# A change to a kernel

A Trainium2 kernel in Tile. Each change is traced through the code before it is run; then its result is given, and at the end why.

## The inputs

The reference program's inputs, by name, type and shape:

~~~text
x: float32 [1, 256, 512]
ctx_1024: float32 [1, 25088, 512]
L0_xattn_Wq: float32 [128, 512]
L0_xattn_bq: float32 [128]
L0_xattn_Wk: float32 [128, 512]
L0_xattn_bk: float32 [128]
L0_xattn_Wv: float32 [512, 512]
L0_xattn_bv: float32 [512]
L0_attn_W_kv_down: float32 [512, 128]
L0_attn_W_k_up: float32 [128, 512]
L0_attn_W_v_up: float32 [128, 512]
L0_attn_W_q: float32 [512, 512]
L0_attn_W_q_rope: float32 [512, 32]
L0_attn_W_k_rope: float32 [128, 32]
L0_attn_W_o: float32 [512, 512]
L0_ffn_gate_w: float32 [8, 512]
L0_ffn_wg: float32 [8, 512, 128]
L0_ffn_wu: float32 [8, 512, 128]
L0_ffn_wd: float32 [8, 128, 512]
~~~

## The kernel

This version passes the check below.

~~~python
import math
from contextlib import ExitStack
import concourse.bass as bass
import concourse.tile as tile
from concourse import mybir
from concourse._compat import with_exitstack
F32 = mybir.dt.float32
FPR = mybir.dt.float32r
BF16 = mybir.dt.bfloat16
AF = mybir.ActivationFunctionType
ALU = mybir.AluOpType
PSUM = bass.MemoryType.PSUM
P = 128
EPS = 1e-5
NEG = -1e30
SPIN = 9
@with_exitstack
def perceiver_block_kernel(
    es: ExitStack,
    tc: tile.TileContext,
    x: bass.AP,
    ctx: bass.AP,
    ctxT: bass.AP,
    wqT: bass.AP,
    wkT: bass.AP,
    wvT: bass.AP,
    bq: bass.AP,
    bk: bass.AP,
    bv: bass.AP,
    wkq: bass.AP,
    wkup: bass.AP,
    wvup: bass.AP,
    wqa: bass.AP,
    wkr: bass.AP,
    wo: bass.AP,
    gate: bass.AP,
    wg: bass.AP,
    wu: bass.AP,
    wd: bass.AP,
    consts: bass.AP,
    out: bass.AP,
):
    nc = tc.nc
    NG = ctxT.shape[0]
    cp = es.enter_context(tc.tile_pool(name="cp", bufs=1))
    w8 = es.enter_context(tc.tile_pool(name="w8", bufs=6))
    b2 = es.enter_context(tc.tile_pool(name="b2", bufs=2, space=PSUM))
    b1 = es.enter_context(tc.tile_pool(name="b1", bufs=2, space=PSUM))
    cc = es.enter_context(tc.tile_pool(name="cc", bufs=2, space=PSUM))
    def psum2():
        return b2.tile([P, 1024], F32, tag="b2", name="b2t")
    def psum1():
        return b1.tile([P, 512], F32, tag="b1", name="b1t")
    def psumc():
        return cc.tile([P, 512], F32, tag="cc", name="cct")
    def mm3(ps, pairs, first=True, last=True):
        n = 3 * len(pairs)
        i = 0
        for sh, sl, mh, ml in pairs:
            for w, m in ((sh, mh), (sl, mh), (sh, ml)):
                nc.tensor.matmul(ps, lhsT=w, rhs=m, start=first and i == 0, stop=last and i == n - 1)
                i += 1
    def mm_hi(ps, pairs):
        for i, (sh, sl, mh, ml) in enumerate(pairs):
            nc.tensor.matmul(ps, lhsT=sh, rhs=mh, start=i == 0, stop=False)
            nc.tensor.matmul(ps, lhsT=sh, rhs=ml, start=False, stop=False)
    def mm_lo(ps, pairs):
        for i, (sh, sl, mh, ml) in enumerate(pairs):
            nc.tensor.matmul(ps, lhsT=sl, rhs=mh, start=False, stop=i == len(pairs) - 1)
    main = ExitStack()
    mp = main.enter_context(tc.tile_pool(name="mp", bufs=1))
    raw = main.enter_context(tc.tile_pool(name="raw", bufs=2))
    spl = main.enter_context(tc.tile_pool(name="spl", bufs=3))
    zp = main.enter_context(tc.tile_pool(name="zp", bufs=2))
    xs = cp.tile([P, 2, 512], F32, name="xs")
    con = cp.tile([P, 768], F32, name="con")
    wk = mp.tile([P, 4, 128], F32, name="wk")
    wq = mp.tile([P, 4, 128], F32, name="wq")
    bqt = cp.tile([P, 1], F32, name="bqt")
    bkt = cp.tile([P, 1], F32, name="bkt")
    bvb = cp.tile([P, 512], F32, name="bvb")
    gw = cp.tile([P, 4, 8], F32, name="gw")
    ctxv = ctx.rearrange("(g p j) d -> g p j d", p=P, j=4)
    RT, RN, ST, SN, KP, K, Z = {}, {}, {}, {}, {}, {}, {}
    def load_t(g, part=None):
        if g < NG:
            if g not in RT:
                RT[g] = raw.tile([P, 4, 512], F32, tag="xT", name="xT")
            c = slice(0, 4) if part is None else slice(part, part + 1)
            nc.sync.dma_start(RT[g][:, c, :], ctxT[g][:, c, :])
    def load_n(g, parts=1):
        if 0 <= g < NG:
            b = raw.tile([P, 4, 512], F32, tag="xN", name="xN")
            for i in range(0, 4, 4 // parts):
                c = slice(i, i + 4 // parts)
                nc.sync.dma_start(b[:, c, :], ctxv[g][:, c, :])
            RN[g] = b
    xv = x.rearrange("(t p) d -> p t d", p=P)
    nc.sync.dma_start(wk[:, 0, :], wkT[:, 0, :])
    load_t(0, 0)
    nc.sync.dma_start(wk[:, 1:4, :], wkT[:, 1:4, :])
    nc.sync.dma_start(xs[:, 0, :], xv[:, 0, :])
    nc.sync.dma_start(xs[:, 1, :], xv[:, 1, :])
    for c in range(1, 4):
        load_t(0, c)
    nc.sync.dma_start(con[:, 0:P], consts[:, 0:P])
    nc.sync.dma_start(wq, wqT)
    nc.sync.dma_start(bkt, bk.rearrange("(p o) -> p o", o=1))
    nc.sync.dma_start(bqt, bq.rearrange("(p o) -> p o", o=1))
    for c in range(4):
        load_t(1, c)
    load_n(0, 2)
    load_t(2)
    load_n(1)
    load_t(3)
    ident = con[:, 0:128]
    tabq = con[:, 128:384]
    tabk = con[:, 384:640]
    cmask = con[:, 640:768]
    mh = cp.tile([P, 1], F32, name="mh")
    nc.gpsimd.memset(mh, -0.5)
    ones = cp.tile([P, 1], F32, name="ones")
    nc.gpsimd.memset(ones, 1.0)
    warm = cp.tile([P, 1], F32, name="warm")
    nc.scalar.activation(warm, ones, AF.Sigmoid)
    idle = mp.tile([P, 512], BF16, tag="stage", name="idle", bufs=2)
    nc.vector.memset(idle, 0.0)
    spin = psum2()
    for _ in range(SPIN):
        nc.tensor.matmul(spin[:, 0:512], lhsT=idle[:, 0:P], rhs=idle, start=True, stop=True)
    zacc = mp.tile([P, 4, 256], F32, name="zacc")
    nc.gpsimd.memset(zacc, 0.0)
    def row_stats(t):
        s6 = cp.tile([P, 6], F32, name="s6", bufs=2)
        mv = cp.tile([P, 2], F32, name="mv", bufs=2)
        rs = cp.tile([P, 1], F32, name="rs", bufs=2)
        nc.vector.bn_stats(s6, xs[:, t, :])
        nc.vector.bn_aggr(mv, s6)
        nc.vector.tensor_scalar_add(rs, mv[:, 1:2], EPS)
        nc.gpsimd.tensor_tensor(rs, rs, mh, ALU.pow)
        return mv, rs
    def normalize(dst, t, mv, rs):
        nc.vector.tensor_scalar(dst, xs[:, t, :], mv[:, 0:1], rs, ALU.subtract, ALU.mult)
    def layer_norm(dst, t):
        normalize(dst, t, *row_stats(t))
    def transposed(src, bank=psum1):
        ps = bank()
        for c in range(4):
            nc.tensor.transpose(ps[:, c * P : (c + 1) * P], src[:, c * P : (c + 1) * P], ident)
        return ps.rearrange("p (c q) -> p c q", c=4)
    def split(h, l, a):
        nc.scalar.copy(h, a)
        nc.vector.tensor_tensor(l, a, h.bitcast(F32), ALU.subtract)
    def half_tiles(nm):
        return [[spl.tile([P, 2, 512], FPR, tag=n + nm, name=n + nm) for n in "hl"] for _ in range(2)]
    def split_t(g, part=None):
        if g < NG:
            a = RT[g]
            if g not in ST:
                ST[g] = half_tiles("T")
            if part is None:
                for i, (h, l) in enumerate(ST[g]):
                    split(h, l, a[:, 2 * i : 2 * i + 2, :])
            else:
                h, l = ST[g][part // 2]
                split(h[:, part % 2, :], l[:, part % 2, :], a[:, part, :])
    def split_n(g, part=None):
        if 0 <= g < NG:
            b = RN[g]
            if g not in SN:
                SN[g] = half_tiles("N")
            for i in range(2) if part is None else (part,):
                h, l = SN[g][i]
                split(h, l, b[:, 2 * i : 2 * i + 2, :])
    def keys_product(g, cs):
        if g not in KP:
            KP[g] = psum1()
        mm3(KP[g], [(wkh[:, c, :], wkl[:, c, :], *(m[:, c % 2, :] for m in ST[g][c // 2])) for c in cs],
            first=cs[0] == 0, last=cs[-1] == 3)
    def keys_out(g):
        ps = KP.pop(g)
        kh = zp.tile([P, 512], FPR, name="kh")
        kl = zp.tile([P, 512], FPR, name="kl")
        nc.scalar.activation(kh, ps, AF.Identity, bias=bkt)
        nc.vector.scalar_tensor_tensor(kl, ps, bkt, kh.bitcast(F32), ALU.add, ALU.subtract)
        K[g] = (kh, kl)
    def keys(g):
        if g < NG:
            keys_product(g, range(4))
            keys_out(g)
    zscale = 1.0 / math.sqrt(128.0)
    def scores_product(g):
        kh, kl = K.pop(g)
        ps = psum2().rearrange("p (j q) -> p j q", j=4)
        for j in range(4):
            s = slice(j * P, (j + 1) * P)
            mm3(ps[:, j, :], [(kh[:, s], kl[:, s], qh, ql)])
        return ps
    def scores_out(g, ps, parts=1):
        zh = zp.tile([P, 4, 256], FPR, name="zh")
        z = zp.tile([P, 4, 256], F32, tag="z", name="z", bufs=1)
        zl = zp.tile([P, 4, 256], FPR, name="zl")
        for i in range(0, 4, 4 // parts):
            c = slice(i, i + 4 // parts)
            nc.scalar.activation(zh[:, c], ps[:, c], AF.Sigmoid, scale=zscale)
            nc.scalar.activation(z[:, c], ps[:, c], AF.Sigmoid, scale=zscale)
            nc.vector.tensor_tensor(zl[:, c], z[:, c], zh.bitcast(F32)[:, c], ALU.subtract)
        nc.gpsimd.tensor_tensor(zacc, zacc, z, ALU.add)
        if g == NG - 1:
            nc.scalar.activation(warm, z[:, 0, 0:1], AF.Exp)
        Z[g] = (zh, zl)
    def scores(g):
        if 0 <= g < NG:
            scores_out(g, scores_product(g))
    def mix(g, qs=(0, 1), js=range(4)):
        zh, zl = Z[g]
        for j in js:
            h, l = (m[:, j % 2, :] for m in SN[g][j // 2])
            for q in qs:
                s = slice(q * P, (q + 1) * P)
                mm3(ups[q], [(zh[:, j, s], zl[:, j, s], h, l)],
                    first=g == 0 and j == 0, last=g == NG - 1 and j == 3)
    def weight(pool, shape, src, name, tag=None):
        h = pool.tile(shape, FPR, tag=tag or name + "h", name=name + "h")
        l = pool.tile(shape, FPR, tag=tag or name + "l", name=name + "l")
        cut = shape[1] if len(shape) == 2 else 1024 // shape[2]
        def step(s):
            f = src[:, s]
            a = mp.tile([P, 1024], F32, tag="stage", name="stage", bufs=2)
            n = math.prod(f.shape[1:])
            a = a[:, :n]
            if len(shape) == 3:
                a = a.rearrange("p (c n) -> p c n", n=shape[2])
            nc.sync.dma_start(a, f)
            nc.gpsimd.tensor_copy(h[:, s], a)
            nc.gpsimd.tensor_tensor(l[:, s], a, h.bitcast(F32)[:, s], ALU.subtract)
        return h, l, [lambda i=i: step(slice(i, min(shape[1], i + cut))) for i in range(0, shape[1], cut)]
    wv_h, wv_l, st_wv = weight(w8, [P, 4, 512], wvT, "wv", "w8")
    wqa_h, wqa_l, st_wqa = weight(w8, [P, 4, 512], wqa, "wqa", "w8")
    wo_h, wo_l, st_wo = weight(w8, [P, 4, 512], wo, "wo", "w8")
    wkq_h, wkq_l, st_wkq = weight(cp, [P, 4, 256], wkq, "wkq")
    kup_h, kup_l, st_kup = weight(cp, [P, 512], wkup, "kup")
    vup_h, vup_l, st_vup = weight(cp, [P, 512], wvup, "vup")
    wkr_h, wkr_l, st_wkr = weight(cp, [P, 128], wkr, "wkr")
    side = []
    for st in (st_wv, st_wkq, st_kup, st_vup, st_wkr, st_wqa, st_wo):
        side += st
    side.append(lambda: nc.sync.dma_start(bvb, bv.partition_broadcast(P)))
    side.append(lambda: nc.sync.dma_start(gw, gate))
    side.append(lambda: nc.sync.dma_start(con[:, P:], consts[:, P:]))
    ordered = ExitStack()
    ordered.enter_context(tc.manual_schedule())
    wkh = mp.tile([P, 4, 128], FPR, name="wkh")
    wkl = mp.tile([P, 4, 128], FPR, name="wkl")
    xn = zp.tile([P, 2, 512], F32, tag="z", name="xn", bufs=1)
    xnT = zp.tile([P, 4, 256], F32, tag="zh", name="xnT")
    split(wkh[:, 0, :], wkl[:, 0, :], wk[:, 0, :])
    split_t(0, 0)
    keys_product(0, (0,))
    split(wkh[:, 1:4, :], wkl[:, 1:4, :], wk[:, 1:4, :])
    st = [row_stats(t) for t in range(2)]
    split_t(0, 1)
    keys_product(0, (1,))
    for t in range(2):
        normalize(xn[:, t, :], t, *st[t])
    pt = [transposed(xn[:, t, :], psumc) for t in range(2)]
    split_t(0, 2)
    split_t(0, 3)
    for t in range(2):
        nc.scalar.copy(xnT[:, :, t * P : (t + 1) * P], pt[t])
    keys_product(0, (2, 3))
    qps = psumc()[:, :256]
    for c in range(4):
        nc.tensor.matmul(qps, lhsT=wq[:, c, :], rhs=xnT[:, c, :], start=c == 0, stop=c == 3)
    split_t(1, 0)
    keys_out(0)
    split_t(1, 1)
    qh = mp.tile([P, 256], FPR, name="qh")
    ql = mp.tile([P, 256], FPR, name="ql")
    nc.scalar.activation(qh, qps, AF.Identity, bias=bqt)
    nc.vector.scalar_tensor_tensor(ql, qps, bqt, qh.bitcast(F32), ALU.add, ALU.subtract)
    keys_product(1, (0, 1))
    split_t(1, 2)
    split_t(1, 3)
    ps = scores_product(0)
    split_n(0, 0)
    scores_out(0, ps, 2)
    keys_product(1, (2, 3))
    keys_out(1)
    split_n(0, 1)
    ups = [psumc() for _ in range(2)]
    split_t(2)
    mix(0)
    for i in range(2, NG + 1):
        if i > 2:
            load_t(i + 1)
        load_n(i)
        split_t(i + 1)
        keys(i)
        scores(i - 1)
        split_n(i - 1)
        if 2 < i < NG:
            mix(i - 2)
        if i >= 6:
            for _ in range(-(-len(side) // max(1, NG - 2 - i))):
                if side:
                    side.pop(0)()
    assert not side
    us = zp.tile([P, 2, 512], F32, tag="z", name="us", bufs=1)
    uh = mp.tile([P, 4, 256], FPR, tag="stage", name="uh", bufs=2)
    ul = mp.tile([P, 4, 256], FPR, tag="stage", name="ul", bufs=2)
    def rows(t):
        return slice(t * P, (t + 1) * P)
    def hi_lo(h, l, ps):
        nc.scalar.copy(h, ps)
        nc.vector.tensor_tensor(l, ps, h.bitcast(F32), ALU.subtract)
    def product(t, lhs_h, lhs_l, w_h, w_l, cs, ps):
        mm3(ps, [(lhs_h[:, c, rows(t)], lhs_l[:, c, rows(t)], w_h[:, c, :], w_l[:, c, :]) for c in cs],
            first=cs[0] == 0, last=cs[-1] == 3)
    def add_rows(t, ps):
        nc.vector.tensor_tensor(xs[:, t, :], ps, xs[:, t, :], ALU.add)
    mix(NG - 2, (0,))
    mix(NG - 2, (1,), (0, 1))
    mix(NG - 1, (0,))
    zrow = zp.tile([P, 256], F32, tag="kh", name="zrow")
    nc.vector.reduce_sum(zrow, zacc.rearrange("p j q -> p q j"), axis=mybir.AxisListType.X)
    nc.scalar.copy(us[:, 0, :], ups[0])
    mix(NG - 2, (1,), (2, 3))
    hi_lo(uh[:, :, rows(0)], ul[:, :, rows(0)], transposed(us[:, 0, :]))
    zps = psum2()
    zsum = cp.tile([P, 2], F32, name="zsum")
    for t in range(2):
        nc.tensor.matmul(zps[:, t : t + 1], lhsT=zrow[:, rows(t)], rhs=ones, start=True, stop=True)
    nc.vector.tensor_copy(zsum, zps[:, 0:2])
    for t in range(2):
        nc.vector.scalar_tensor_tensor(xs[:, t, :], bvb, zsum[:, t : t + 1], xs[:, t, :], ALU.mult, ALU.add)
    mix(NG - 1, (1,))
    nc.scalar.copy(us[:, 1, :], ups[1])
    x1 = [psumc() for _ in range(2)]
    product(0, uh, ul, wv_h, wv_l, (0, 1), x1[0])
    ut = transposed(us[:, 1, :])
    product(0, uh, ul, wv_h, wv_l, (2, 3), x1[0])
    hi_lo(uh[:, :, rows(1)], ul[:, :, rows(1)], ut)
    product(1, uh, ul, wv_h, wv_l, range(4), x1[1])
    add_rows(0, x1[0])
    main.close()
    fp = es.enter_context(tc.tile_pool(name="fp", bufs=1))
    wg_h = fp.tile([P, 4, 1024], FPR, name="wgh")
    wg_l = fp.tile([P, 4, 1024], FPR, name="wgl")
    wu_f = [w8.tile([P, 2, 1024], F32, tag="w8", name=f"wuf{k}") for k in range(2)]
    nxh = [fp.tile([P, 4, P], FPR, name=f"nxh{t}") for t in range(2)]
    nxl = [fp.tile([P, 4, P], FPR, name=f"nxl{t}") for t in range(2)]
    at = ExitStack()
    ap = at.enter_context(tc.tile_pool(name="ap", bufs=1))
    aq = at.enter_context(tc.tile_pool(name="aq", bufs=2))
    kd = [[ap.tile([P, 4, 256], FPR, name=f"kd{n}{c}") for c in range(4)] for n in "hl"]
    zero = ap.tile([P, 1, 1], F32, name="zero")
    nc.vector.memset(zero, 0.0)
    def clear(n, c, eng):
        eng(kd[n][c], zero.to_broadcast([P, 4, 256]))
    stage = []
    def wg_load(c):
        a = aq.tile([P, 1024], F32, tag="e", name="wgs")
        nc.sync.dma_start(a, wg[:, c, :])
        stage.append(a)
    def wg_hi(c):
        nc.scalar.copy(wg_h[:, c, :], stage[c])
    def wg_lo(c):
        for i in range(2):
            s = slice(i * 512, (i + 1) * 512)
            nc.gpsimd.tensor_tensor(wg_l[:, c, s], stage[c][:, s], wg_h.bitcast(F32)[:, c, s], ALU.subtract)
    wg_load(0)
    wg_load(1)
    nat = [ap.tile([P, 768], F32, tag=f"nat{t}", name=f"nat{t}") for t in range(2)]
    qth = ap.tile([P, 4, 256], FPR, name="qth")
    qtl = ap.tile([P, 4, 256], FPR, name="qtl")
    cqh = ap.tile([P, 2, 256], FPR, name="cqh")
    cql = ap.tile([P, 2, 256], FPR, name="cql")
    v = ap.tile([P, 2, 512], F32, name="v")
    xn = [aq.tile([P, 512], F32, tag="xn", name="xn") for _ in range(2)]
    xh = [aq.tile([P, 4, P], FPR, tag="xh", name="xh") for _ in range(2)]
    xl = [aq.tile([P, 4, P], FPR, tag="xl", name="xl") for _ in range(2)]
    ckh, ckl = cqh[:, 0, :], cql[:, 0, :]
    qrh, qrl = cqh[:, 1, :], cql[:, 1, :]
    def terms(t, w_h, w_l):
        return [(xh[t][:, c, :], xl[t][:, c, :], w_h[:, c, :], w_l[:, c, :]) for c in range(4)]
    def natural(t, ps):
        nc.scalar.copy(nat[t][:, 512:640], ps[:, 512:640])
        nc.vector.tensor_tensor(nat[t][:, 640:768], ps[:, 640:768], tabq[:, rows(t)], ALU.mult)
        nc.scalar.copy(nat[t][:, 0:512], ps[:, 0:512])
    def turn_ck(t):
        ps = psum1()[:, :256]
        for c in range(2):
            nc.tensor.transpose(ps[:, rows(c)], nat[t][:, 512 + c * P : 512 + (c + 1) * P], ident)
        return ps.rearrange("p (c q) -> p c q", c=2)
    def values(t):
        ps = psumc()
        mm3(ps, [(ckh[:, rows(t)], ckl[:, rows(t)], vup_h, vup_l)])
        return ps
    s0 = row_stats(0)
    for c in range(2):
        clear(0, c, nc.scalar.copy)
        clear(1, c, nc.scalar.copy)
    normalize(xn[0], 0, *s0)
    pt0 = transposed(xn[0])
    nc.scalar.copy(xh[0], pt0)
    add_rows(1, x1[1])
    s1 = row_stats(1)
    nc.vector.tensor_tensor(xl[0], pt0, xh[0].bitcast(F32), ALU.subtract)
    wg_hi(0)
    wg_hi(1)
    pq0 = psum2()
    tk, tq = terms(0, wkq_h, wkq_l), terms(0, wqa_h, wqa_l)
    mm_hi(pq0[:, 512:768], tk)
    mm_hi(pq0[:, 0:512], tq)
    normalize(xn[1], 1, *s1)
    wg_lo(0)
    wg_lo(1)
    wg_load(2)
    wg_load(3)
    pt1 = transposed(xn[1])
    mm_lo(pq0[:, 512:768], tk)
    mm_lo(pq0[:, 0:512], tq)
    hi_lo(xh[1], xl[1], pt1)
    natural(0, pq0)
    clear(0, 2, nc.vector.tensor_copy)
    pq1 = psum2()
    tk, tq = terms(1, wkq_h, wkq_l), terms(1, wqa_h, wqa_l)
    mm_hi(pq1[:, 512:768], tk)
    mm_hi(pq1[:, 0:512], tq)
    tc0 = turn_ck(0)
    tq0 = transposed(nat[0])
    mm_lo(pq1[:, 512:768], tk)
    mm_lo(pq1[:, 0:512], tq)
    hi_lo(cqh[:, :, rows(0)], cql[:, :, rows(0)], tc0)
    hi_lo(qth[:, :, rows(0)], qtl[:, :, rows(0)], tq0)
    natural(1, pq1)
    v0 = values(0)
    tc1 = turn_ck(1)
    tq1 = transposed(nat[1])
    hi_lo(cqh[:, :, rows(1)], cql[:, :, rows(1)], tc1)
    pr = psumc()[:, :256]
    mm3(pr, [(wkr_h, wkr_l, ckh, ckl)])
    krf = aq.tile([P, 256], F32, tag="rb", name="krf")
    krh = ap.tile([P, 256], FPR, name="krh")
    krl = ap.tile([P, 256], FPR, name="krl")
    nc.vector.tensor_tensor(krf, pr, tabk, ALU.mult)
    nc.scalar.copy(krh, krf)
    nc.vector.tensor_tensor(krl, krf, krh.bitcast(F32), ALU.subtract)
    pk = psum2().rearrange("p (c k) -> p c k", c=4)
    def k_chunk(c):
        s = slice(c * P, (c + 1) * P)
        mm3(pk[:, c, :], [(kup_h[:, s], kup_l[:, s], ckh, ckl)])
    def k_blocks(c):
        kh, kl = kd[0][c], kd[1][c]
        parts = [slice(32 * j, 32 * (j + 1)) for j in range(4)]
        for j, r in enumerate(parts):
            nc.scalar.copy(kh[r, j, :], pk[r, c, :])
        for j, r in enumerate(parts):
            nc.vector.tensor_tensor(kl[r, j, :], pk[r, c, :], kh.bitcast(F32)[r, j, :], ALU.subtract)
    k_chunk(0)
    k_chunk(1)
    k_blocks(0)
    rm = ap.tile([P, 2, 256], F32, name="rm")
    ps = psum1()
    for t in range(2):
        mm3(ps[:, t * 256 : (t + 1) * 256], [(qrh[:, rows(t)], qrl[:, rows(t)], krh, krl)])
    nc.vector.tensor_tensor(rm[:, 0, 0:P], ps[:, 0:P], cmask, ALU.add)
    nc.vector.tensor_tensor(rm[:, 1, P : 2 * P], ps[:, 256 + P : 512], cmask, ALU.add)
    nc.vector.tensor_copy(rm[:, 1, 0:P], ps[:, 256 : 256 + P])
    k_chunk(2)
    k_chunk(3)
    k_blocks(1)
    hi_lo(qth[:, :, rows(1)], qtl[:, :, rows(1)], tq1)
    nc.scalar.copy(v[:, 0, :], v0)
    clear(1, 2, nc.scalar.copy)
    clear(0, 3, nc.vector.tensor_copy)
    clear(1, 3, nc.scalar.copy)
    k_blocks(2)
    k_blocks(3)
    v1 = values(1)
    nc.scalar.copy(v[:, 1, :], v1)
    wg_hi(2)
    wg_hi(3)
    wg_lo(2)
    wg_lo(3)
    for k in range(2):
        nc.sync.dma_start(wu_f[k], wu[:, 2 * k : 2 * k + 2, :])
    ath = ap.tile([P, 4, 256], FPR, tag="nat0", name="ath")
    atl = ap.tile([P, 4, 256], FPR, tag="nat1", name="atl")
    class Unit:
        def __init__(self, c, t):
            self.c, self.t, self.w = c, t, (t + 1) * P
        def scores(self):
            c, t, w = self.c, self.t, self.w
            ps = psum2()
            pv = ps[:, : 4 * w].rearrange("p (h k) -> p h k", h=4)
            kh, kl = kd[0][c], kd[1][c]
            for b in range(t + 1):
                hs = slice(0, 4) if t == 0 else slice(2 * b, 2 * b + 2)
                mm3(pv[:, hs, :], [(qth[:, c, rows(t)], qtl[:, c, rows(t)], kh[:, hs, :w], kl[:, hs, :w])])
            self.e = aq.tile([P, 4, 256], F32, tag="e", name="e")
            self.nb = aq.tile([P, 4], F32, name="nb", bufs=3)
            for h in range(4):
                nc.vector.tensor_tensor_reduce(self.e[:, h, :w], pv[:, h, :], rm[:, t, :w], -0.125, 3e38,
                                               ALU.add, ALU.min, self.nb[:, h : h + 1])
        def exp(self):
            e, w = self.e, self.w
            self.sums = aq.tile([P, 4], F32, name="sums", bufs=3)
            for h in range(4):
                nc.scalar.activation(e[:, h, :w], e[:, h, :w], AF.Exp, bias=self.nb[:, h : h + 1], scale=-1.0,
                                     accum_out=self.sums[:, h : h + 1])
        def invert(self):
            self.ri = aq.tile([P, 128], F32, name="ri")
            nc.vector.reciprocal(self.sums, self.sums)
            nc.gpsimd.tensor_copy(self.ri.rearrange("p (h d) -> p h d", h=4),
                                  self.sums.unsqueeze(2).to_broadcast([P, 4, 32]))
        def turn(self):
            self.pt = aq.tile([P, 2, 4, 128], F32, name="pt")
            for b in range(self.t + 1):
                ps = psum1()
                for h in range(4):
                    nc.tensor.transpose(ps[:, h * P : (h + 1) * P], self.e[:, h, b * P : (b + 1) * P], ident)
                eng = nc.vector.tensor_copy if b == 0 else nc.scalar.copy
                eng(self.pt[:, b], ps.rearrange("p (h q) -> p h q", h=4))
        def mixed(self):
            c, t = self.c, self.t
            ps = psumc()
            for b in range(t + 1):
                for h in range(4):
                    r = slice(32 * h, 32 * (h + 1))
                    n = slice((4 * c + h) * 32, (4 * c + h + 1) * 32)
                    nc.tensor.matmul(ps[r, 0:P], lhsT=v[:, b, n], rhs=self.pt[:, b, h, :], start=b == 0, stop=b == t)
            nc.tensor.matmul(ps[:, P : 2 * P], lhsT=self.ri, rhs=ident, start=True, stop=True)
            rb = aq.tile([P, P], F32, tag="rb", name="rb")
            at = aq.tile([P, P], F32, name="at")
            nc.scalar.copy(rb, ps[:, P : 2 * P])
            nc.vector.tensor_tensor(at, ps[:, 0:P], rb, ALU.mult)
            nc.scalar.copy(ath[:, c, rows(t)], at)
            nc.vector.tensor_tensor(atl[:, c, rows(t)], at, ath.bitcast(F32)[:, c, rows(t)], ALU.subtract)
    def normed(t):
        xn = aq.tile([P, 512], F32, tag="xn", name="fxn")
        layer_norm(xn, t)
        hi_lo(nxh[t], nxl[t], transposed(xn))
    units = [Unit(c, t) for c, t in ((0, 0), (1, 0), (0, 1), (2, 0), (1, 1), (3, 0), (2, 1), (3, 1))]
    n = len(units)
    units[0].scores()
    for i in range(n + 2):
        if 1 <= i <= n:
            units[i - 1].turn()
        if i + 1 < n:
            units[i + 1].scores()
        if i < n:
            units[i].exp()
        if 1 <= i <= n:
            units[i - 1].invert()
        if i >= 2:
            u = units[i - 2]
            u.mixed()
            if (u.c, u.t) == (3, 0):
                x2 = psumc()
                product(0, ath, atl, wo_h, wo_l, range(4), x2)
                add_rows(0, x2)
                normed(0)
    x2 = psumc()
    product(1, ath, atl, wo_h, wo_l, range(4), x2)
    add_rows(1, x2)
    normed(1)
    at.close()
    ff = es.enter_context(tc.tile_pool(name="ff", bufs=1))
    fq = es.enter_context(tc.tile_pool(name="fq", bufs=2))
    wu_h = ff.tile([P, 4, 1024], FPR, name="wuh")
    wu_l = ff.tile([P, 4, 1024], FPR, name="wul")
    wd_h = [w8.tile([P, 4, 512], FPR, tag="w8", name=f"wd{i}h") for i in range(2)]
    wd_l = [w8.tile([P, 4, 512], FPR, tag="w8", name=f"wd{i}l") for i in range(2)]
    def split_w(h, l, a, eng):
        nc.scalar.copy(h, a)
        eng.tensor_tensor(l, a, h.bitcast(F32), ALU.subtract)
    hot = [ff.tile([P, 8], F32, name=f"hot{t}") for t in range(2)]
    rank = ff.tile([P, 8], F32, name="rank")
    nc.gpsimd.iota(rank, pattern=[[-1, 8]], base=8, channel_multiplier=0, allow_small_or_imprecise_dtypes=True)
    def route(t):
        ps = psumc()
        n = 0
        for c in range(4):
            for a in (nxh[t], nxl[t]):
                nc.tensor.matmul(ps[:, 0:8], lhsT=a.bitcast(F32)[:, c, :], rhs=gw[:, c, :], start=n == 0, stop=n == 7)
                n += 1
        top = fq.tile([P, 1], F32, name="top")
        cand = fq.tile([P, 8], F32, name="cand")
        best = fq.tile([P, 1], F32, name="best")
        nc.vector.reduce_max(top, ps[:, 0:8], axis=mybir.AxisListType.X)
        nc.vector.scalar_tensor_tensor(cand, ps[:, 0:8], top, rank, ALU.is_ge, ALU.mult)
        nc.vector.reduce_max(best, cand, axis=mybir.AxisListType.X)
        nc.vector.tensor_scalar(hot[t], rank, best, None, ALU.is_equal)
    def expand(t, i, ps, k):
        wh, wl = ((wg_h, wg_l), (wu_h, wu_l))[k]
        s = slice(i * 512, (i + 1) * 512)
        mm3(ps[:, k * 512 : (k + 1) * 512], [(nxh[t][:, c, :], nxl[t][:, c, :], wh[:, c, s], wl[:, c, s]) for c in range(4)])
    def inter(t, i, ps):
        r = fq.tile([P, 512], F32, name="r")
        f = fq.tile([P, 512], F32, name="f")
        for e in range(4):
            b = slice(e * P, (e + 1) * P)
            nc.scalar.activation(r[:, b], ps[:, b], AF.Relu, scale=hot[t][:, 4 * i + e : 4 * i + e + 1])
        nc.vector.tensor_tensor(f, ps[:, 512:1024], r, ALU.mult)
        nc.vector.tensor_tensor(f, f, r, ALU.mult)
        return f
    ith = [[fq.tile([P, 4, P], FPR, name=f"ith{i}") for i in range(2)] for t in range(2)]
    itl = [[fq.tile([P, 4, P], FPR, name=f"itl{i}") for i in range(2)] for t in range(2)]
    def turn(t, i, f):
        hi_lo(ith[t][i], itl[t][i], transposed(f))
    def down(t, i):
        mm3(ys[t], [(ith[t][i][:, e, :], itl[t][i][:, e, :], wd_h[i][:, e, :], wd_l[i][:, e, :]) for e in range(4)],
            first=i == 0, last=i == 1)
    def finish(t):
        o = fq.tile([P, 512], F32, name="o")
        nc.vector.tensor_tensor(o, ys[t], xs[:, t, :], ALU.add)
        nc.sync.dma_start(out[rows(t), :], o)
    wds = []
    for k in range(2):
        a = fq.tile([P, 2, 512], F32, name="wds")
        nc.sync.dma_start(a, wd[:, 2 * k : 2 * k + 2, :])
        wds.append(a)
    def wd_split(k):
        s = slice(2 * (k % 2), 2 * (k % 2) + 2)
        split_w(wd_h[k // 2][:, s, :], wd_l[k // 2][:, s, :], wds[k], nc.gpsimd)
        if k < 2:
            a = fq.tile([P, 2, 512], F32, name="wds")
            nc.sync.dma_start(a, wd[:, 2 * k + 4 : 2 * k + 6, :])
            wds.append(a)
    for c in range(4):
        split_w(wu_h[:, c, :], wu_l[:, c, :], wu_f[c // 2][:, c % 2, :], (nc.vector, nc.gpsimd)[c % 2])
    p00, p01 = psum2(), psum2()
    expand(0, 0, p00, 0)
    route(0)
    expand(0, 1, p01, 0)
    expand(0, 0, p00, 1)
    route(1)
    f00 = inter(0, 0, p00)
    expand(0, 1, p01, 1)
    for k in range(2):
        wd_split(k)
    f01 = inter(0, 1, p01)
    ys = [psumc() for _ in range(2)]
    p10 = psum2()
    expand(1, 0, p10, 0)
    turn(0, 0, f00)
    expand(1, 0, p10, 1)
    turn(0, 1, f01)
    for k in range(2, 4):
        wd_split(k)
    f10 = inter(1, 0, p10)
    p11 = psum2()
    expand(1, 1, p11, 0)
    expand(1, 1, p11, 1)
    turn(1, 0, f10)
    down(0, 0)
    f11 = inter(1, 1, p11)
    down(0, 1)
    finish(0)
    down(1, 0)
    turn(1, 1, f11)
    down(1, 1)
    finish(1)
    ordered.close()
def layout(inputs):
    import numpy as np
    def arr(n):
        return np.asarray(inputs[n])
    def cols(a):
        d, n = a.shape
        return a.reshape(d // P, P, n).transpose(1, 0, 2)
    x = arr("x")
    ctx = arr("ctx_1024")
    T, D = x.shape[1:]
    S = ctx.shape[1]
    half = 16
    swap = np.r_[half : 2 * half, 0:half]
    wqr = arr("L0_attn_W_q_rope")
    wkr = arr("L0_attn_W_k_rope")
    wg = arr("L0_ffn_wg")
    wu = arr("L0_ffn_wu")
    E = wg.shape[0]
    inv = np.float32(1.0) / np.float32(10000.0) ** (np.arange(0, 32, 2, dtype=np.float32) / np.float32(32))
    fr = np.outer(np.arange(T, dtype=np.float32), inv)
    cos, sin = np.cos(fr).T, np.sin(fr).T
    c = np.concatenate([cos, cos])
    s = np.concatenate([-sin, sin])
    consts = np.zeros((P, 768), np.float32)
    consts[:, 0:128] = np.eye(P)
    consts[:, 128:384] = np.concatenate([c, s, c, s]).T.reshape(2, P, P).transpose(1, 0, 2).reshape(P, 256)
    consts[:, 384:640] = np.concatenate([c, s, s, c])
    consts[:, 640:768] = np.triu(np.full((P, P), NEG, np.float32), 1)
    d = {
        "x": x[0],
        "ctx": ctx[0],
        "ctxT": ctx[0].reshape(S // 512, P, 4, D // P, P).transpose(0, 4, 3, 2, 1).reshape(S // 512, P, D // P, 512),
        "wqT": cols(arr("L0_xattn_Wq").T),
        "wkT": cols(arr("L0_xattn_Wk").T),
        "wvT": cols(arr("L0_xattn_Wv").T),
        "bq": arr("L0_xattn_bq"),
        "bk": arr("L0_xattn_bk"),
        "bv": arr("L0_xattn_bv"),
        "wkq": cols(np.concatenate([arr("L0_attn_W_kv_down"), wqr, wqr[:, swap], wqr, wqr[:, swap]], axis=1)),
        "wkup": arr("L0_attn_W_k_up"),
        "wvup": arr("L0_attn_W_v_up"),
        "wqa": cols(arr("L0_attn_W_q")),
        "wkr": np.concatenate([wkr, wkr[:, swap], wkr[:, swap], wkr], axis=1),
        "wo": cols(arr("L0_attn_W_o")),
        "gate": cols(arr("L0_ffn_gate_w").T),
        "wg": cols(wg.transpose(1, 0, 2).reshape(D, E * P)),
        "wu": cols(wu.transpose(1, 0, 2).reshape(D, E * P)),
        "wd": arr("L0_ffn_wd").transpose(1, 0, 2),
        "consts": consts,
    }
    return {k: np.ascontiguousarray(a) for k, a in d.items()}
def kernel(**inputs):
    import numpy as _np
    import concourse.bacc as _bacc
    from concourse.bass_utils import run_bass_kernel_spmd as _run
    nc = _bacc.Bacc("TRN2", target_bir_lowering=False, num_devices=1)
    data = layout(inputs)
    arrays, args = {}, []
    for name, a in data.items():
        arrays[f"in_{name}_dram"] = a
        args.append(nc.dram_tensor(f"in_{name}_dram", a.shape, mybir.dt.from_np(a.dtype), kind="ExternalInput").ap())
    shape = inputs["x"].shape
    args.append(nc.dram_tensor("out_0_dram", tuple(shape[1:]), F32, kind="ExternalOutput").ap())
    with tile.TileContext(nc, schedule_with_timeline_sim=True) as tc:
        perceiver_block_kernel(tc, *args)
    r = _run(nc, [arrays], core_ids=[0])
    return _np.asarray(r.results[0]["out_0_dram"]).reshape(shape)
~~~

## The check

Each version is built for the chip and then run in the instruction-level simulator with its race detector on. The run must end, and the outputs must be finite and agree with the reference within bounds. A version can fail by a data race, a semaphore race, a deadlock, NaN or inf, wrong values, a read of memory that it has not written, or a refusal by the build. The simulator fills memory that was never written with NaN and refuses most reads of bytes that still belong to an earlier tile. Tile gives a tile its slot at its first write; tiles of one tag take their slots in the order in which the code first writes them, while other ready work may be reordered; a deadlock over slots is found when the kernel is built. The race detector takes semaphore waits and drains, with what follows from them, as order. Queue order serves between TensorE's matmuls and transposes, except in the row-tile case below; on another engine it does not order a compute instruction's write after an earlier compute instruction's read, whatever the distance. It also counts as data races, when nothing orders them, two engines on one PSUM bank and 32-partition quadrant, reads included; two matmuls from different row tiles of one tiling mode into one bank and quadrant; and two Pool instructions in which different Q7 cores both read or both write the same 16 partitions, the cores being counted from each operand's start partition. A wait on an engine's compute instruction covers its earlier compute instructions. Most reads of SBUF or PSUM bytes last written under another tensor's name are refused, padding included.

## Change 1, to the kernel above

~~~diff
--- before.py
+++ after.py
@@ -119,6 +119,8 @@
     cmask = con[:, 640:768]
     mh = cp.tile([P, 1], F32, name="mh")
     nc.gpsimd.memset(mh, -0.5)
+    zero = cp.tile([P, 1, 1], F32, name="zero")
+    nc.gpsimd.memset(zero, 0.0)
     ones = cp.tile([P, 1], F32, name="ones")
     nc.gpsimd.memset(ones, 1.0)
     warm = cp.tile([P, 1], F32, name="warm")
@@ -342,7 +344,6 @@
     product(0, uh, ul, wv_h, wv_l, (2, 3), x1[0])
     hi_lo(uh[:, :, rows(1)], ul[:, :, rows(1)], ut)
     product(1, uh, ul, wv_h, wv_l, range(4), x1[1])
-    add_rows(0, x1[0])
     main.close()
     fp = es.enter_context(tc.tile_pool(name="fp", bufs=1))
     wg_h = fp.tile([P, 4, 1024], FPR, name="wgh")
@@ -354,8 +355,6 @@
     ap = at.enter_context(tc.tile_pool(name="ap", bufs=1))
     aq = at.enter_context(tc.tile_pool(name="aq", bufs=2))
     kd = [[ap.tile([P, 4, 256], FPR, name=f"kd{n}{c}") for c in range(4)] for n in "hl"]
-    zero = ap.tile([P, 1, 1], F32, name="zero")
-    nc.vector.memset(zero, 0.0)
     def clear(n, c, eng):
         eng(kd[n][c], zero.to_broadcast([P, 4, 256]))
     stage = []
@@ -397,10 +396,11 @@
         ps = psumc()
         mm3(ps, [(ckh[:, rows(t)], ckl[:, rows(t)], vup_h, vup_l)])
         return ps
-    s0 = row_stats(0)
     for c in range(2):
         clear(0, c, nc.scalar.copy)
         clear(1, c, nc.scalar.copy)
+    add_rows(0, x1[0])
+    s0 = row_stats(0)
     normalize(xn[0], 0, *s0)
     pt0 = transposed(xn[0])
     nc.scalar.copy(xh[0], pt0)
@@ -414,6 +414,9 @@
     mm_hi(pq0[:, 512:768], tk)
     mm_hi(pq0[:, 0:512], tq)
     normalize(xn[1], 1, *s1)
+    for c in range(2, 4):
+        clear(0, c, nc.vector.tensor_copy)
+        clear(1, c, nc.vector.tensor_copy)
     wg_lo(0)
     wg_lo(1)
     wg_load(2)
@@ -423,7 +426,8 @@
     mm_lo(pq0[:, 0:512], tq)
     hi_lo(xh[1], xl[1], pt1)
     natural(0, pq0)
-    clear(0, 2, nc.vector.tensor_copy)
+    wg_hi(2)
+    wg_lo(2)
     pq1 = psum2()
     tk, tq = terms(1, wkq_h, wkq_l), terms(1, wqa_h, wqa_l)
     mm_hi(pq1[:, 512:768], tk)
@@ -434,6 +438,8 @@
     mm_lo(pq1[:, 0:512], tq)
     hi_lo(cqh[:, :, rows(0)], cql[:, :, rows(0)], tc0)
     hi_lo(qth[:, :, rows(0)], qtl[:, :, rows(0)], tq0)
+    wg_hi(3)
+    wg_lo(3)
     natural(1, pq1)
     v0 = values(0)
     tc1 = turn_ck(1)
@@ -458,8 +464,8 @@
             nc.scalar.copy(kh[r, j, :], pk[r, c, :])
         for j, r in enumerate(parts):
             nc.vector.tensor_tensor(kl[r, j, :], pk[r, c, :], kh.bitcast(F32)[r, j, :], ALU.subtract)
-    k_chunk(0)
-    k_chunk(1)
+    for c in range(4):
+        k_chunk(c)
     k_blocks(0)
     rm = ap.tile([P, 2, 256], F32, name="rm")
     ps = psum1()
@@ -468,22 +474,9 @@
     nc.vector.tensor_tensor(rm[:, 0, 0:P], ps[:, 0:P], cmask, ALU.add)
     nc.vector.tensor_tensor(rm[:, 1, P : 2 * P], ps[:, 256 + P : 512], cmask, ALU.add)
     nc.vector.tensor_copy(rm[:, 1, 0:P], ps[:, 256 : 256 + P])
-    k_chunk(2)
-    k_chunk(3)
     k_blocks(1)
-    hi_lo(qth[:, :, rows(1)], qtl[:, :, rows(1)], tq1)
     nc.scalar.copy(v[:, 0, :], v0)
-    clear(1, 2, nc.scalar.copy)
-    clear(0, 3, nc.vector.tensor_copy)
-    clear(1, 3, nc.scalar.copy)
-    k_blocks(2)
-    k_blocks(3)
     v1 = values(1)
-    nc.scalar.copy(v[:, 1, :], v1)
-    wg_hi(2)
-    wg_hi(3)
-    wg_lo(2)
-    wg_lo(3)
     for k in range(2):
         nc.sync.dma_start(wu_f[k], wu[:, 2 * k : 2 * k + 2, :])
     ath = ap.tile([P, 4, 256], FPR, tag="nat0", name="ath")
@@ -545,7 +538,11 @@
     units = [Unit(c, t) for c, t in ((0, 0), (1, 0), (0, 1), (2, 0), (1, 1), (3, 0), (2, 1), (3, 1))]
     n = len(units)
     units[0].scores()
+    hi_lo(qth[:, :, rows(1)], qtl[:, :, rows(1)], tq1)
+    nc.scalar.copy(v[:, 1, :], v1)
     for i in range(n + 2):
+        if i in (0, 1):
+            k_blocks(i + 2)
         if 1 <= i <= n:
             units[i - 1].turn()
         if i + 1 < n:
~~~

### Trace

**Step 1. Hunks in order.**
- H1: `zero` [P,1,1] F32 moves into pool `cp`, written by a gpsimd memset.
- H2: `add_rows(0, x1[0])` leaves its place before `main.close()`.
- H3: the `ap` version of `zero` and its vector memset go.
- H4: the ACT clears of `kd[*][0..1]` come first, then `add_rows(0)`, then `row_stats(0)`.
- H5: `kd[*][2..3]` are cleared on DVE after `normalize(xn[1])`.
- H6, H7: `wg_hi/wg_lo(2)` follow `natural(0)`, and `(3)` follow the `qth` rows(0) split. Tag `e` is touched.
- H8: all four `k_chunk`s run together into `pk` (tag b2, two banks).
- H9: three of the old clears, `k_blocks(2..3)`, the rows(1) split of `tq1`, the `v1` copy and the old wg splits are removed.
- H10: the `tq1` split and `v1` copy follow `units[0].scores()`. `k_blocks(2)` runs at i=0 and `k_blocks(3)` at i=1.

**Step 2. Is `zero` written before use, and does it fit?** `nc.gpsimd.memset(zero, 0.0)` writes the same name that `zero.to_broadcast([P, 4, 256])` reads, and it is SBUF only. Sizes per partition, small tiles padded to 32 B:
- `cp`: 26752 B large (xs 4096, con 3072, bvb 2048, gw 128, wkq 8192, kup 4096, vup 4096, wkr 1024), small 384, plus 32 for `zero` = 27168.
- `w8`: 6 × 8192 = 49152. Together 76320.
- Main phase: mp 22528, raw 32768, spl 49152, zp 28672 = 133120. Total 209440.
- Attention phase: fp 40960, ap 61440, aq 32960, plus 76320 = 211680. Here `zero` only changed pool.

Usable space is about 208 KiB. Both sums stay below it, by about 3,400 and 1,150 B.

**Step 3. Does the later `add_rows(0)` read something closed or overwritten?** `x1[0]` is from `cc`, a PSUM pool that stays open across `main.close()`, and `xs` is in `cp`. The next cc tiles first written are `v0`, `pr`, `v1`. `v0` comes after both add_rows calls in program order. `row_stats(0)` now stands after `add_rows(0)`, so it still reads the updated row. The ACT clears need main-pool storage, whose last readers are PE products and splits already issued; none waits on a clear. No cycle there.

**Step 4. Are the clears complete before the blocks?** `kd[0][c]` and `kd[1][c]` for c=2,3 are both cleared in H5, before either `k_blocks(2)` or `(3)`. `clear(1, c, nc.vector.tensor_copy)` and the later `kl[r, j, :]` write are both DVE, write after write, which Tile tracks too and orders with a wait. `kh` is cleared by DVE and written by ACT, a tracked write dependency that Tile turns into a semaphore wait. For c=0,1 the clears precede as before. The blocks write partitions 32j to 32j+31 from the same partitions of `pk`, so operands stay legal. All eight tiles are zero off the blocks.

**Step 5. Tag `e`.** wgs0 and wgs1 take the two slots. `wg_load(2)` and `(3)` wait for `wg_lo(0)` and `wg_lo(1)`, issued just before. `wg_hi(2)` waits only on that DMA, and `wg_lo(2)` on `wg_hi(2)`. The first unit `e` tile is written in `units[0].scores()`, after both `wg_lo(2)` and `wg_lo(3)`. The order wgs2, wgs3, e0, e1 needs nothing issued later. `stage[c]` exists for c=2,3, since the loads precede both splits.

**Step 6. `pk` contents.** Chunks 0 and 1 share the first bank, 2 and 3 the second. The Trainium skill's PSUM page says a starting matmul clears the written-bits of the whole bank in the quadrants written, not the data. Each `k_chunk` finishes its three matmuls before the next starts, so chunk 0's sum is complete when chunk 1 clears bits. Nothing accumulates onto an interrupted group.

**Step 7. Slots of tag b2, the tight place.** Order of first writes: pq0 (A), pq1 (B), pk (A after `natural(0)`), u0 (B after `natural(1)`). At i=0, `k_blocks(2)` reads pk, then `units[1].scores()` needs a slot while pk is held until `k_blocks(3)` at i=1. Does u1 wait for pk? A strict rotation would give it A, with the release behind later work: DVE reaches `k_blocks(3)` after u1's reduces, a cycle. Allocation is instead from a pool of free slots. u0 ends at its four `tensor_tensor_reduce` instructions, all issued before u1, so B comes free and u1 takes it. At i=1, `k_blocks(3)` releases A ahead of `units[2].scores()`. At i=2, u3 takes whichever is free. At the last trips no scores remain. One slot suffices for u1.

**Step 8. Tag b1.** tc0, tq0, tc1, tq1, then the rope `ps`. tc1 is split into `cqh` rows(1) before `ps`, so `ps` takes that slot while tq1 stays live. The next psum1 is `units[0].turn()` at i=1, after `hi_lo(... tq1)`. No wait on later work arises.

**Step 9. Tag cc.** v0 and pr are held; `nc.scalar.copy(v[:, 0, :], v0)` precedes `v1 = values(1)`, and pr ends at `krf`. v1 is copied before the loop, and the first `mixed()` is at i=2, which has both slots.

**Step 10. Do the units read late data too early?** u0=(0,0) needs `kd[*][0]` and `qth` rows(0): both done. u1=(1,0) needs `kd[*][1]`: done. u2=(0,1), scored at i=1, needs rows(1), split before the loop. u3=(2,0), scored at i=2, follows `k_blocks(2)`. u5=(3,0), scored at i=4, follows `k_blocks(3)`. `v[:, 1]` is first used by `mixed` of u2 at i=4. `ath` and `atl` first write at i=2, long after the transposes that read nat0 and nat1.

**Step 11. Bank collisions.** ACT then DVE read the same bank of `pk` in `k_blocks`; Tile's bank tracker orders same-bank pairs of two engines in one tensor. u0 and u1 are in B's banks while `pk` sits in A's, so PE writes there do not meet the block reads. The `tq1` and `v1` reads use b1 and cc banks.

**Step 12. Forecast.** Only reordering remains, with each producer still ahead of its reader. The riskiest access is u1's first write to b2 while `pk` is unread for chunk 3; it is closed by u0's `nc.vector.tensor_tensor_reduce` calls, which free the other slot. If slots rotated strictly, a build deadlock would be met first. Expected result: a pass.

Verdict before the run: it passes the check (chance of passing: 82 in 100).

### Result

The version passed the check.

## Why change 1 passed

A near version read memory that it had not written, or went out of bounds:

~~~text
RuntimeError: Attempt to read data for sbuf tensor kdh2_4291 (id: 806) accessed memory that's potentially conflicting with
  - xN_3987 (line 93, id: 760)
~~~

From that version to this one:

~~~diff
--- before.py
+++ after.py
@@ -415,4 +415,7 @@
     mm_hi(pq0[:, 0:512], tq)
     normalize(xn[1], 1, *s1)
+    for c in range(2, 4):
+        clear(0, c, nc.vector.tensor_copy)
+        clear(1, c, nc.vector.tensor_copy)
     wg_lo(0)
     wg_lo(1)
~~~

`k_blocks` writes only the four diagonal blocks of each `kd` tile (`kh[r, j, :]` and `kl[r, j, :]`, with partitions 32j to 32j+31 at head j), but `scores` feeds `kh[:, hs, :w]` over all 128 partitions. Twelve of the sixteen blocks per tile therefore depend on a clear.

The change removes every old clear of chunks 2 and 3 and supplies `for c in range(2, 4):` with `clear(0, c, nc.vector.tensor_copy)` and `clear(1, c, nc.vector.tensor_copy)`. These come before `k_blocks(2)` and `k_blocks(3)`, so the later block writes are not wiped.

The near version lacks exactly those three lines. Its message names tensor `kdh2_4291` over bytes of `xN_3987`, a tile of the closed `raw` pool. The reader is likely the `mm3` of unit (2, 0), since the message names no instruction.

The rule comes from the check and the message: most reads of bytes last written under another tensor's name are refused, this one included. On a chip, stale context data in the off-diagonal blocks would mix other heads' query rows into the scores (not run).

The moved `k_blocks` also hold: `k_blocks(3)` is issued before `units[2].scores()`, and unit 1 can take the `b2` slot that unit 0's reduces free.

The trace in hindsight. The forecast was right. Step 4 decided it: both halves of chunks 2 and 3 are cleared before their blocks, and "All eight tiles are zero off the blocks" is what the near version loses. The recount gives 209440 and 211680 bytes, leaving about 3,400 and 1,150. Step 7 relied on slots coming from a free pool rather than strict rotation; the build that passed settles that no slot cycle exists.

To carry over. When clears of a block-diagonal operand are moved, list every tile half and chunk that is read in full, and confirm that each has one clear under its own name before its partial writes.
